# A change to a kernel

A Trainium2 kernel in raw Bass. Each change is traced through the code before it is run; then its result is given, and at the end why.

## The inputs

From the reference program:

~~~python
kernel_name = 'mk_perceiver_d2_seqx_r8_4ee57b'
~~~

The reference program's inputs, by name, type and shape:

~~~text
x: float32 [16, 64, 256]
ctx_512: float32 [16, 128, 64]
L0_xattn_Wq: float32 [2048, 256]
L0_xattn_w_kc_q: float32 [16, 128, 192]
L0_xattn_w_kc_kv: float32 [16, 128, 64]
L0_xattn_W_qr: float32 [16, 192, 64]
L0_xattn_W_kr: float32 [16, 64, 64]
L0_xattn_Wo: float32 [256, 2048]
L0_attn_c_attn_w: float32 [256, 768]
L0_attn_c_attn_b: float32 [768]
L0_attn_c_proj_w: float32 [256, 256]
L0_attn_c_proj_b: float32 [256]
L0_attn_cam_gate: float32 [128]
L0_attn_cam_w0: float32 [1]
L0_attn_cam_w1: float32 [1]
L0_ffn_w_gate: float32 [1024, 256]
L0_ffn_w_up: float32 [1024, 256]
L0_ffn_w_down: float32 [256, 1024]
L0_ffn_ln_weight: float32 [1024]
L1_xattn_Wq: float32 [2048, 256]
L1_xattn_w_kc_q: float32 [16, 128, 192]
L1_xattn_w_kc_kv: float32 [16, 128, 64]
L1_xattn_W_qr: float32 [16, 192, 64]
L1_xattn_W_kr: float32 [16, 64, 64]
L1_xattn_Wo: float32 [256, 2048]
L1_attn_W_Q: float32 [16, 256, 128]
L1_attn_b_Q: float32 [16, 128]
L1_attn_W_K: float32 [16, 256, 128]
L1_attn_b_K: float32 [16, 128]
L1_attn_W_V: float32 [16, 256, 128]
L1_attn_b_V: float32 [16, 128]
L1_attn_W_O: float32 [16, 128, 256]
L1_attn_b_O: float32 [256]
L1_ffn_w_gating: float32 [2, 256, 1024]
L1_ffn_w_linear: float32 [1024, 256]
~~~

## The kernel

This version passes the check below. Parts that the changes do not touch are left out, as marked.

~~~python
from contextlib import ExitStack
import numpy as np
import concourse.bass as bass
from concourse import mybir
ALU = mybir.AluOpType
ACT = mybir.ActivationFunctionType
AX = mybir.AxisListType
F32 = mybir.dt.float32
F16 = mybir.dt.float16
BF16 = mybir.dt.bfloat16
F8 = mybir.dt.float8e4
P = 128
B, S, D = 16, 64, 256
L, DC, DCQ, R, K = 128, 64, 192, 64, 128
H = 16
PAIRS = H // 2
TILES = B * S // P
CC = D // P
TH = TILES // 2
BH = B // 2
# ... lines 21 to 31 left out
def wait(eng, sem, value):
    if isinstance(value, int) and value <= 0:
        return
    eng.wait_ge(sem, value)
# ... lines 36 to 38 left out
def accumulate(nc, out, factors):
    last = len(factors) - 1
    for n, (lhs, rhs) in enumerate(factors):
        mm = nc.tensor.matmul(out, lhs, rhs, start=(n == 0), stop=(n == last))
    return mm
def split_factors(hi, lo, other_hi, other_lo):
    return [(hi, other_hi), (hi, other_lo), (lo, other_hi)]
def normalise_steps(nc, g, tag, first_bank=6, store=None, groups=((0, TH), (TH, TILES))):
    m = g.m
    moments_done, rstd_done = g.sem(f"{tag}_moments"), g.sem(f"{tag}_rstd")
    normed, turned = g.sem(f"{tag}_normed"), g.sem(f"{tag}_turned")
# ... lines 50 to 61 left out
        rows = slice(*groups[q])
# ... lines 63 to 66 left out
        rows = slice(*groups[q])
# ... lines 68 to 118 left out
def rotate_keys_steps(nc, g, own):
# ... lines 120 to 142 left out
    bank = [g.bank[k][:] for k in (6, 7)]
# ... lines 144 to 162 left out
    keys = Fields()
    keys.sync, keys.gpsimd, keys.tensor, keys.scalar, keys.vector = sync, gpsimd, tensor, scalar, vector
# ... lines 165 to 173 left out
def latent_query_steps(nc, g, tag, done, first_bank, products=1):
    m = g.m
    hi_done, lo_done = g.sem(f"{tag}_q_hi"), g.sem(f"{tag}_q_lo")
    HD = P // 2
# ... lines 178 to 183 left out
    def low(dve, n, u, half):
        dve.wait_ge(hi_done, 2 * (2 * n + half) + 2)
        src = g.bank[first_bank + half][:].rearrange("p (b s) -> p b s", b=BH)
        for e in range(2):
            at = (slice(half * BH, (half + 1) * BH), 2 * n + e)
# ... lines 189 to 193 left out
def prepare_attention_weights(nc, g, own):
    m, a = g.m, g.a
    raw = own.enter_context(nc.sbuf_tensor("raw_attn", [P, CC, 3 * D], F32))
# ... lines 197 to 243 left out
        after(nc.gpsimd.tensor_tensor(out=inverse[:], in0=m.ffn_mean[:], in1=minus_one[:], op=ALU.pow))
# ... lines 245 to 253 left out
def cross_project_plain(nc, g):
    m, a = g.m, g.a
    Q2 = DCQ // 2
    with ExitStack() as own:
        def sb(name, shape, dt):
            return own.enter_context(nc.sbuf_tensor(name, shape, dt))
# ... lines 260 to 277 left out
        LOADS = 6
        KEY_GROUPS = {1: (0, 1), PAIRS - 2: (2, 3)}
        prep = prepare_attention_weights(nc, g, own)
        keys = rotate_keys_steps(nc, g, own)
# ... lines 282 to 310 left out
        def _(pe):
# ... lines 312 to 341 left out
            def project(n, u, half):
# ... lines 343 to 346 left out
                factors = []
                for c in range(CC):
                    xs = [x[:, c, half * TH:(half + 1) * TH, :] for x in (m.xt_hi, m.xt_lo)]
# ... lines 350 to 428 left out
def cross_attention(nc, g, tag, ahead=None):
    m = g.m
    HP = PAIRS // 2
    with ExitStack() as own:
        def sb(name, shape, dt):
            return own.enter_context(nc.sbuf_tensor(f"{tag}_{name}", shape, dt))
        probs = [sb(f"probs{u}", [P, PAIRS, L], F32) for u in range(2)]
        probs_t = [sb(f"probs_t{u}", [P, PAIRS, P], F32) for u in range(2)]
        keys = [sb(f"keys{u}", [P, DC], F32) for u in range(2)]
# ... lines 438 to 444 left out
        turned, turn_kept = g.sem(f"{tag}_turned"), g.sem(f"{tag}_turn_kept")
        keys_kept = g.sem(f"{tag}_keys")
        mixed, mix_high, mix_kept = g.sem(f"{tag}_mixed"), g.sem(f"{tag}_mix_high"), g.sem(f"{tag}_mix_kept")
# ... lines 448 to 451 left out
        turn_bank = [g.bank[k][:].rearrange("p (n l) -> p n l", n=HP) for k in (2, 3)]
        mix_bank, out_bank = g.bank[4][:], g.bank[5][:, 0:D]
        mix_view = mix_bank.rearrange("p (n s) -> p n s", n=PAIRS)
# ... lines 455 to 459 left out
        def tile_loop(eng, step, after=lambda i: None):
# ... lines 461 to 470 left out
        def _(pe):
# ... lines 472 to 478 left out
            def score(j, u):
                for q in range(2):
                    wait(pe, exped, 2 * j + q - 3)
                    for n in range(HP):
                        at = 2 * (q * HP + n)
# ... lines 484 to 487 left out
            def mix(b, u):
# ... lines 489 to 495 left out
            def output(t, u, v):
# ... lines 497 to 499 left out
                for n in range(u * HP, (u + 1) * HP):
                    hi, lo = (c[v][:, n, :, :].rearrange("p b s -> p (b s)") for c in (ctx_hi, ctx_lo))
                    factors = split_factors(hi, lo, m.out_hi[:, n, :], m.out_lo[:, n, :])
# ... lines 503 to 549 left out
        def _(pool):
            def step(i, v, head, middle, tail):
                if not head:
                    return
                for u in range(2):
# ... lines 555 to 557 left out
                    for q in range(2):
                        at = slice(q * HP, (q + 1) * HP)
# ... lines 560 to 569 left out
        def _(dve):
            def invert(j, u, q):
                at = slice(q * HP, (q + 1) * HP)
# ... lines 573 to 575 left out
            def step(i, v, head, middle, tail):
                for u in range(2):
                    j, b = 2 * i + u, 2 * i + u - 2
                    for q in range(2):
                        if middle:
                            at = slice(q * HP, (q + 1) * HP)
# ... lines 582 to 586 left out
                    if head:
                        for q in range(2):
                            at = slice(q * HP, (q + 1) * HP)
# ... lines 590 to 611 left out
def self_attention_cam(nc, g, ln):
    m = g.m
    SCALE = 1.0 / float(np.sqrt(D // H))
    with ExitStack() as own:
        def sb(name, shape, dt=F32):
            return own.enter_context(nc.sbuf_tensor(f"sa_{name}", shape, dt))
# ... lines 618 to 621 left out
        probs_t = [sb(f"probs_t{w}", [P, P]) for w in range(2)]
# ... lines 623 to 628 left out
        qk_done, v_done = g.sem("sa_qk_done"), g.sem("sa_v_done")
        qk_kept, v_kept = g.sem("sa_qk_kept"), g.sem("sa_v_kept")
# ... lines 631 to 635 left out
        turned = [g.sem(f"sa_turned{w}") for w in range(2)]
        turn_kept = [g.sem(f"sa_turn_kept{w}") for w in range(2)]
        cam_done, cam_tanh, cam_kept = g.sem("sa_cam_done"), g.sem("sa_cam_tanh"), g.sem("sa_cam_kept")
        mixed, mix_kept = g.sem("sa_mixed"), g.sem("sa_mix_kept")
# ... lines 640 to 642 left out
        v_bank, out_bank = g.bank[1][:, 0:D], g.bank[5][:, 0:D]
        score_bank = [g.bank[2][:, w * P:(w + 1) * P] for w in range(2)]
        turn_bank = [g.bank[3][:, 0:P], g.bank[6][:, 0:P]]
        cam_bank = g.bank[4][:, 0:P]
        mix_bank = g.bank[7][:, 0:D].rearrange("p (c n) -> p c n", c=CC)
# ... lines 648 to 670 left out
        def _(pe):
# ... lines 672 to 675 left out
            def project_qk(i):
                wait(pe, qk_kept, i)
                for k in range(4):
                    factors = []
# ... lines 680 to 684 left out
            def project_v(i):
                wait(pe, v_kept, i)
                factors = []
# ... lines 688 to 737 left out
        def _(act):
# ... lines 739 to 742 left out
            def softmax_exp(w, t):
                act.wait_ge(maxed[w], t + 1)
                wait(act, turned[w], t)
                nc.scalar.activation(probs[w][:], masked[w][:], ACT.Exp, bias=neg_max[w][:], scale=-1.0,
                                     accum_out=total[w][:]).then_inc(exped[w], 1)
            def keep_turned(w, t, used):
                act.wait_ge(turned[w], t + 1)
                wait(act, used, t)
                nc.scalar.activation(probs_t[w][:], turn_bank[w], ACT.Copy).then_inc(turn_kept[w], 1)
            def step(i, u, head, tail, ahead):
# ... lines 753 to 770 left out
                if tail:
                    act.wait_ge(mixed, t + 1)
                    wait(act, out_done, t)
                    nc.scalar.activation(ctx_t[:], mix_bank, ACT.Copy).then_inc(mix_kept, 1)
            tile_loop(act, step)
        @block.vector
        def _(dve):
            dve.wait_ge(g.l0_loaded, 16 * L0_LOADS)
            nc.vector.scalar_tensor_tensor(layer_weight[:], m.cam_w1[:], 0.5, m.cam_w0[:],
                                           ALU.mult, ALU.add).then_inc(weighed, 1)
            dve.wait_ge(weighed, 2)
            nc.vector.tensor_scalar(sig[:], sig[:], 1.0, None, ALU.add).then_inc(weighed, 1)
# ... lines 783 to 786 left out
            def softmax_max(w, t):
# ... lines 788 to 791 left out
                nc.vector.tensor_tensor_reduce(
                    out=masked[w][:], in0=score_bank[w], in1=m.mask[:], scale=-SCALE, scalar=BIG,
                    op0=ALU.add, op1=ALU.min, accum_out=neg_max[w][:]).then_inc(maxed[w], 1)
# ... lines 795 to 800 left out
            def keep_qk(i, u):
                dve.wait_ge(qk_done, i + 1)
                wait(dve, scored[1], i - 1)
                nc.vector.tensor_tensor(qk[u][:], qk_bank, m.qk_bias[:].unsqueeze(2).broadcast_to([P, 4, P]),
                                        ALU.add).then_inc(qk_kept, 1)
            def keep_v(i, u):
                dve.wait_ge(v_done, i + 1)
                wait(dve, mixed, i - 1)
                nc.vector.tensor_tensor(v[u][:], v_bank, m.v_bias[:], ALU.add).then_inc(v_kept, 1)
            def step(i, u, head, tail, ahead):
# ... lines 811 to 833 left out
                if tail:
                    dve.wait_ge(out_done, t + 1)
                    dve.wait_ge(biased, 2)
                    nc.vector.tensor_tensor(m.x[:, t, :], m.x[:, t, :], out_bank,
                                            ALU.add).then_inc(added, 1)
# ... lines 839 to 841 left out
def ternary_ffn(nc, g):
    m = g.m
    FT, TWOS = FFN // P, TILES // 2
    with ExitStack() as own:
        def sb(name, shape, dt=F32):
            return own.enter_context(nc.sbuf_tensor(f"tf_{name}", shape, dt))
# ... lines 848 to 932 left out
        def _(act):
            def keep_x(q):
                act.wait_ge(x_turned, q + 1)
                nc.scalar.activation(x_t[:, :, q * TH:(q + 1) * TH, :], x_bank, ACT.Copy).then_inc(x_kept, 1)
# ... lines 937 to 942 left out
            def keep_h(t):
                act.wait_ge(h_turned, t + 1)
                wait(act, down_done, t - 1)
                nc.scalar.activation(h_t[t % 2][:], h_bank, ACT.Copy).then_inc(h_kept, 1)
# ... lines 947 to 962 left out
        def _(dve):
            def round_rows(q):
# ... lines 965 to 981 left out
                nc.vector.tensor_scalar(x_int[:, rows, :], rounded[:, rows, :], ROUND, QUANT_MAX,
                                        ALU.subtract, ALU.min).then_inc(x_ready, 1)
# ... lines 984 to 990 left out
            def mean_squares(k):
# ... lines 992 to 997 left out
                nc.vector.tensor_scalar(mean_sq[:, rows], mean_sq[:, rows], 1.0 / FFN, RMS_EPS,
                                        ALU.mult, ALU.add).then_inc(mean_done, 1)
            def round_h(k):
# ... lines 1001 to 1023 left out
                nc.vector.tensor_scalar(h_int[u][:], h[u][:], ROUND, QUANT_MAX,
                                        ALU.subtract, ALU.min).then_inc(h_ready, 1)
            def add(t):
                dve.wait_ge(down_done, t + 1)
                nc.vector.scalar_tensor_tensor(m.x[:, t, :], down_bank[t % 2], down_scale[:, t:t + 1],
                                               m.x[:, t, :], ALU.mult, ALU.add).then_inc(added, 1)
# ... lines 1030 to 1056 left out
def cross_project_rotary(nc, g):
    m, a = g.m, g.a
    QUADS, NCH, HALF = PAIRS // 2, 3, DCQ // 2
    UNITS = 2 * QUADS
    ORDER = (0, 2, 1)
    with ExitStack() as own:
        def sb(name, shape, dt=F32):
            return own.enter_context(nc.sbuf_tensor(f"r1_{name}", shape, dt))
# ... lines 1065 to 1071 left out
        turned = [sb(f"turned{r}", [P, 2, TH * P]) for r in range(3)]
        table_a, table_b = sb("table_a", [P, NCH, 2, S]), sb("table_b", [P, NCH, 2, S])
        loaded = g.r1_loaded
        tables, cleared = g.sem("r1_tables"), g.sem("r1_cleared")
# ... lines 1076 to 1086 left out
        LOADS, HD = 6, P // 2
# ... lines 1088 to 1095 left out
        def _(pool):
            for v in range(2):
                nc.gpsimd.memset(fold_outer[v][:], 0.0).then_inc(cleared, 1)
            ln.gpsimd(pool)
            for k in range(STEPS):
                pool.wait_ge(multiplied, 2 * k + 2)
                wait(pool, folded, k - 2)
                nc.gpsimd.tensor_tensor(out=turned[k % 3][:], in0=times_a[k % 2][:], in1=times_b[k % 2][:],
                                        op=ALU.add).then_inc(rotated, 1)
# ... lines 1105 to 1114 left out
        def _(pe):
# ... lines 1116 to 1125 left out
            def multiply_a(quad):
# ... lines 1127 to 1129 left out
                for w in range(2):
                    for c, p0, rows, h, f0 in A_PARTS:
                        at = w * HALF + f0
# ... lines 1133 to 1142 left out
            def big(k, w):
                unit, c = k // NCH, ORDER[k % NCH]
                quad, half = unit // 2, unit % 2
                if quad == 0 and k % NCH == 0 and w == 0:
                    pe.wait_ge(ln.ready, (half + 1) * ln.ready_count // 2)
# ... lines 1148 to 1151 left out
                factors = []
                for q in range(CC):
                    xs = [x[:, q, half * TH:(half + 1) * TH, :] for x in (m.xt_hi, m.xt_lo)]
                    ws = [t[quad % 2][:, q, w, c * P:(c + 1) * P] for t in (big_hi, big_lo)]
                    factors += split_factors(*ws, *xs)
                accumulate(nc, big_bank[index % 3], factors).then_inc(big_done, 1)
# ... lines 1158 to 1199 left out
        def _(act):
            def keep_g(quad, e):
# ... lines 1202 to 1204 left out
                for c in range(CC):
                    nc.scalar.activation(
                        big_hi[quad % 2][:, c, :, e * DCQ:(e + 1) * DCQ].rearrange("p w (h f) -> p w h f", h=2),
                        g_bank[c], ACT.Copy).then_inc(g_hi, 1)
            def keep_a(quad):
# ... lines 1210 to 1212 left out
                if quad < 2:
                    act.wait_ge(cleared, 2)
                nc.scalar.activation(fold_inner[v][:], a_bank[:, :, 1, :], ACT.Copy)
                for c, p0, rows, side in KEPT:
                    e = nc.scalar.activation(fold_outer[v][p0:p0 + rows, :, c // 2, side * DC:(side + 1) * DC],
                                             a_bank[p0:p0 + rows, :, c, :], ACT.Copy)
                e.then_inc(a_kept, 1)
            def keep_o(quad):
                act.wait_ge(o_done, quad + 1)
                nc.scalar.activation(m.out_hi[:, 2 * quad:2 * quad + 2, :], o_bank, ACT.Copy).then_inc(o_high, 1)
            def high(unit, side):
                act.wait_ge(folded, NCH * (unit + 1))
                n, half = 2 * (unit // 2) + side, unit % 2
                src = latent_bank[side][:].rearrange("p (b s) -> p b s", b=BH)
                for e in range(2):
                    nc.scalar.activation(m.q_stack[0:HD, half * BH:(half + 1) * BH, 2 * n + e, :],
                                         src[e * HD:(e + 1) * HD], ACT.Copy).then_inc(q_hi, 1)
# ... lines 1230 to 1249 left out
        def _(dve):
            def keep_g(quad, e):
                n = 2 * quad + e
                at = slice(e * DCQ, (e + 1) * DCQ)
                for c in range(CC):
                    dve.wait_ge(g_hi, CC * n + c + 1)
                    lo, hi = (t[quad % 2][:, c, :, at].rearrange("p w (h f) -> p w h f", h=2)
                              for t in (big_lo, big_hi))
                    ins = nc.vector.tensor_tensor(lo, g_bank[c], hi, ALU.subtract)
                ins.then_inc(g_lo, 1)
            def keep_o(quad):
                dve.wait_ge(o_high, quad + 1)
                pairs = slice(2 * quad, 2 * quad + 2)
                nc.vector.tensor_tensor(m.out_lo[:, pairs, :], o_bank, m.out_hi[:, pairs, :],
                                        ALU.subtract).then_inc(o_kept, 1)
            def rotate(k, w):
# ... lines 1266 to 1269 left out
                src = big_bank[index % 3].rearrange("p (b s) -> p b s", b=BH).unsqueeze(1)\
                    .broadcast_to([P, 2, BH, S])
                nc.vector.tensor_tensor(
                    (times_a, times_b)[w][k % 2][:].rearrange("p t (b s) -> p t b s", b=BH), src,
                    (table_a, table_b)[w][:, c].unsqueeze(2).broadcast_to([P, 2, BH, S]),
                    ALU.mult).then_inc(multiplied, 1)
            def low(unit, side):
                n, half = 2 * (unit // 2) + side, unit % 2
                dve.wait_ge(q_hi, 2 * (2 * unit + side) + 2)
                src = latent_bank[side][:].rearrange("p (b s) -> p b s", b=BH)
                for e in range(2):
                    at = (slice(half * BH, (half + 1) * BH), 2 * n + e)
                    nc.vector.tensor_tensor(m.q_stack[HD:P, at[0], at[1], :], src[e * HD:(e + 1) * HD],
                                            m.q_stack[0:HD, at[0], at[1], :], ALU.subtract).then_inc(q_lo, 1)
# ... lines 1284 to 1320 left out
def split_rotary_high(nc, g, act, n, f, trips):
    m = g.m
    act.wait_ge(g.ra_loaded[f % 2], 16 * trips)
    nc.scalar.activation(m.ra_w_hi[f][:], m.ra_raw[f % 2][:], ACT.Copy).then_inc(g.ra_w_high, 1)
def split_rotary_low(nc, g, pool, n, f):
    m = g.m
    pool.wait_ge(g.ra_w_high, n + 1)
    nc.gpsimd.tensor_tensor(out=m.ra_w_lo[f][:], in0=m.ra_raw[f % 2][:], in1=m.ra_w_hi[f][:],
                            op=ALU.subtract).then_inc(g.ra_split, 1)
# ... lines 1330 to 1341 left out
def self_attention_rotary(nc, g, ln):
    m, a = g.m, g.a
    SCALE = 1.0 / float(np.sqrt(P))
    HD = P // 2
    TP = TH // 2
    with ExitStack() as own:
        def sb(name, shape, dt=F32):
            return own.enter_context(nc.sbuf_tensor(f"ra_{name}", shape, dt))
        raw, bias, v_bias, wo = m.ra_raw, m.ra_bias, m.ra_v_bias, m.ra_wo
        cos, sin, mask, out_bias = m.ra_cos, m.ra_sin, m.ra_mask, m.ra_out_bias
        w_hi, w_lo = m.ra_w_hi, m.ra_w_lo
        direct = [[sb(f"direct{f}{k}", [P, TH, P]) for k in range(2)] for f in range(2)]
        crossed = [sb(f"crossed{k}", [P, TH, P]) for k in range(2)]
# ... lines 1355 to 1361 stand in the diff
        neg_max = [sb(f"neg_max{f}", [P, TH]) for f in range(2)]
        total = [sb(f"total{f}", [P, TH]) for f in range(2)]
        inverse = [sb(f"inverse{f}", [P, TH]) for f in range(2)]
        loaded, bias_loaded, v_bias_loaded, tables = g.ra_loaded, g.ra_bias_loaded, g.ra_v_bias_loaded, g.ra_tables
        biased, w_split, w_high = g.sem("ra_biased"), g.ra_split, g.ra_w_high
        qk_done, v_done, v_kept = g.sem("ra_qk_done"), g.sem("ra_v_done"), g.sem("ra_v_kept")
        crossing, roped = g.sem("ra_crossing"), g.sem("ra_roped")
# ... lines 1369 to 1375 stand in the diff
        summed, added = g.sem("ra_summed"), g.sem("ra_added")
        qk_bank = [g.bank[0], g.bank[1]]
# ... lines 1378 to 1384 stand in the diff
        def unit_loop(eng, step):
            for n in range(4):
                step(n, n % 4, 0, 0)
            with eng.Fori(1, H // 4) as i:
                for f in range(4):
# ... lines 1390 to 1397 left out
        def stages(n):
            if not isinstance(n, int):
# ... lines 1400 to 1402 left out
        def _(sp):
            def load_bias(n):
# ... lines 1405 to 1407 left out
                sp.dma_start(bias[v][:], a["l1_attn_b"][n % H]).then_inc(bias_loaded[v], 16)
            def load_v_bias(n):
                v = n % 2
                sp.wait_ge(v_bias_loaded[v], 16 * (n // 2))
                sp.wait_ge(mix_kept, n - 1)
                sp.dma_start(v_bias[v][:], a["l1_attn_bv"][n % H]).then_inc(v_bias_loaded[v], 16)
# ... lines 1414 to 1418 left out
                if 2 <= n - 2 < UNITS:
                    load_bias(n - 2)
                if 2 <= n - 5 < UNITS:
                    load_v_bias(n - 5)
            for k, name in enumerate(("l1_gate", "l1_up", "l1_down")):
# ... lines 1424 to 1430 stand in the diff
                nc.gpsimd.tensor_tensor(out=m.x[:, rows, :], in0=m.x[:, rows, :],
                                        in1=out_bias[:].unsqueeze(1).broadcast_to([P, TH, D]),
                                        op=ALU.add).then_inc(biased, 1)
            def step(n, f, i, half):
                project, score, mix, out = stages(n)
                e = f % 2
                if project:
                    for k in range(2):
                        pool.wait_ge(crossing, 2 * n + k + 1)
                        nc.gpsimd.tensor_tensor(out=direct[e][k][:], in0=direct[e][k][:],
                                                in1=crossed[k][:], op=ALU.add).then_inc(roped, 1)
                if score:
                    pool.wait_ge(inverted, n)
                    nc.gpsimd.tensor_tensor(out=probs[1 - e][:], in0=probs[1 - e][:],
                                            in1=inverse[1 - e][:].unsqueeze(2).broadcast_to([P, TH, S]),
                                            op=ALU.mult).then_inc(normed, 1)
                if not isinstance(n, int) or n + 2 < UNITS:
                    split_rotary_low(nc, g, pool, n + 2, (f + 2) % 4)
                if isinstance(n, int) and n in (H, UNITS - 4):
                    pool.wait_ge(tables, 64)
                    add_bias(0 if n == H else 1)
                if isinstance(n, int) and n < 4:
                    heads = slice(n * HQ, (n + 1) * HQ)
                    pool.wait_ge(wo_high, n + 1)
                    nc.gpsimd.tensor_tensor(out=wo_lo[:, heads, :], in0=wo[:, heads, :], in1=wo_hi[:, heads, :],
                                            op=ALU.subtract).then_inc(wo_low, 1)
            unit_loop(pool, step)
        @block.tensor
        def _(pe):
            def project_to(n, f, rows, k):
                wait(pe, crossing, 2 * n + k - 1)
                factors = []
                for c in range(CC):
                    xs = [x[:, c, rows, :] for x in (m.xt_hi, m.xt_lo)]
                    factors += split_factors(w_hi[f][:, k, c, :], w_lo[f][:, k, c, :], *xs)
                accumulate(nc, qk_bank[k][:], factors).then_inc(qk_done, 1)
            def output(n, e, half):
                pe.wait_ge(mix_kept, n - 2)
                pe.wait_ge(wo_low, 1 if isinstance(n, int) and n < 4 else 4)
                first, last = (isinstance(n, int) and (n - 3) % H == at for at in (0, H - 1))
# ... lines 1471 to 1473 left out
                head = (n - 3) % H if isinstance(n, int) else n - 3 - half * H
                for q in range(TP):
                    for k in range(2):
                        hi, lo = (z[1 - e][:, 2 * q + k, :] for z in (z_hi, z_lo))
                        factors = split_factors(hi, lo, wo_hi[:, head, :], wo_lo[:, head, :])
                        for j, (lhs, rhs) in enumerate(factors):
                            mm = nc.tensor.matmul(out_bank[q][:, k, :], lhs, rhs,
                                                  start=(first and k == 0 and j == 0),
                                                  stop=(last and j == len(factors) - 1), skip_group_check=True)
                mm.then_inc(summed, 1)
            def step(n, f, i, half):
                project, score, mix, out = stages(n)
                e = f % 2
                rows = slice(half * TH, (half + 1) * TH)
                if isinstance(n, int) and n == H:
                    pe.wait_ge(ln.ready, ln.ready_count)
# ... lines 1490 to 1495 stand in the diff
                    for t in range(TH):
                        for b in range(2):
                            at, k = slice(b * S, (b + 1) * S), t % 2
                            mm = nc.tensor.matmul(score_bank[k * HD:(k + 1) * HD, t - k + b, :], direct[1 - e][0][:, t, at],
# ... lines 1500 to 1509 stand in the diff
                                                 m.ident[:])
                    mm.then_inc(turned, 1)
                if isinstance(n, int) and n == 2:
                    for k in (2, 3):
# ... lines 1514 to 1535 stand in the diff
        def _(act):
            def step(n, f, i, half):
                project, score, mix, out = stages(n)
                e = f % 2
                if not isinstance(n, int) or n + 2 < UNITS:
                    wait(act, v_done, n - 1)
                    split_rotary_high(nc, g, act, n + 2, (f + 2) % 4, 2 * i + f // 2 + 2)
# ... lines 1543 to 1554 stand in the diff
                    for t in range(TH):
                        ins = nc.scalar.activation(probs[1 - e][:, t, :], masked[1 - e][:, t, :], ACT.Exp,
                                                   bias=neg_max[1 - e][:, t:t + 1], scale=-1.0,
                                                   accum_out=total[1 - e][:, t:t + 1])
                    ins.then_inc(exped, 1)
                if project:
                    act.wait_ge(v_done, n + 1)
                    wait(act, mixed, n - 3)
                    nc.scalar.activation(v_sb[f][:], v_bank, ACT.Copy).then_inc(v_kept, 1)
                if mix:
# ... lines 1565 to 1572 stand in the diff
                if isinstance(n, int) and n < 4:
                    act.wait_ge(g.ra_wo_loaded, 16)
                    heads = slice(n * HQ, (n + 1) * HQ)
                    nc.scalar.activation(wo_hi[:, heads, :], wo[:, heads, :], ACT.Copy).then_inc(wo_high, 1)
            unit_loop(act, step)
        @block.vector
        def _(dve):
            def rope(n, e, trips, k):
# ... lines 1581 to 1585 left out
                for dst, lo, out_lo, table, rows in (
                        (direct[e][k], 0, 0, cos, P), (crossed[k], HD, 0, sin, HD),
                        (crossed[k], 0, HD, sin, HD)):
                    ins = nc.vector.scalar_tensor_tensor(
                        dst[out_lo:out_lo + rows].rearrange("p t (b s) -> p (t b) s", b=2),
                        src[lo:lo + rows], bias[e][lo:lo + rows, k:k + 1],
                        table[lo:lo + rows].unsqueeze(1).broadcast_to([rows, BH, S]),
                        ALU.add, ALU.mult)
                ins.then_inc(crossing, 1)
            def step(n, f, i, half):
                project, score, mix, out = stages(n)
# ... lines 1597 to 1602 stand in the diff
                    dve.wait_ge(scored, n)
                    nc.vector.scalar_tensor_tensor(masked[1 - e][:], score_bank, -SCALE,
                                                   mask[:, 0:S].unsqueeze(1).broadcast_to([P, TH, S]),
                                                   ALU.mult, ALU.add).then_inc(limited, 1)
                    dve.wait_ge(limited, n)
                    nc.vector.tensor_reduce(neg_max[1 - e][:], masked[1 - e][:], AX.X, ALU.min).then_inc(maxed, 1)
                if project:
                    rope(n, e, 2 * i + f // 2 + 1, 1)
                if isinstance(n, int) and n == 0:
                    ln.statistics(dve, 1)
                if isinstance(n, int) and n == 1:
                    ln.scale(dve, 1)
                if isinstance(n, int) and n >= 3 and (n - 3) % H == H - 1:
                    dve.wait_ge(biased, (n - 3) // H + 1)
                    dve.wait_ge(summed, n - 2)
                    for q in range(TP):
                        at = slice((n - 3) // H * TH + 2 * q, (n - 3) // H * TH + 2 * q + 2)
                        nc.vector.tensor_tensor(m.x[:, at, :], m.x[:, at, :], out_bank[q],
                                                ALU.add).then_inc(added, 1)
                if score:
# ... lines 1623 to 1633 stand in the diff
            dve.wait_ge(tables, 64)
            unit_loop(dve, step)
def gated_ffn_fp8(nc, g):
    m, a = g.m, g.a
    FT = FFN // P
    with ExitStack() as own:
        def sb(name, shape, dt=F32):
            return own.enter_context(nc.sbuf_tensor(f"gf_{name}", shape, dt))
# ... lines 1642 to 1655 left out
        def store_x8(turn, k):
            return nc.scalar.activation(x8[:, :, 2 * k:2 * k + 2, :], turn, ACT.Copy, saturate=False)
# ... lines 1658 to 1662 left out
        block = own.enter_context(nc.Block())
# ... lines 1664 to 1681 left out
        def _(pe):
            def step(i, u):
                v = 1 - u
                if has(i, 0):
                    for q in range(2):
                        cols = slice(q * 512, (q + 1) * 512)
                        wait(pe, gate_kept, 2 * (i - 1) + q + 1)
                        accumulate(nc, gate_bank[q], [(x8[:, c, i, :], w8[0][:, c, cols])
                                                      for c in range(CC)]).then_inc(gated, 1)
                        wait(pe, up_kept, 2 * (i - 1) + q + 1)
                        accumulate(nc, up_bank[q], [(x8[:, c, i, :], w8[1][:, c, cols])
                                                    for c in range(CC)]).then_inc(upped, 1)
                if has(i, 3):
                    pe.wait_ge(h_kept, i - 2)
                    wait(pe, down_kept, i - 3)
                    accumulate(nc, down_bank, [(h8[v][:, c, :], w8[2][:, c, :])
# ... lines 1698 to 1710 left out
        def _(act):
            def step(i, u):
                v = 1 - u
                if has(i, 0):
                    for q in range(2):
                        act.wait_ge(upped, 2 * i + q + 1)
                        wait(act, multiplied, 2 * (i - 2) + q + 1)
                        nc.scalar.activation(up[u][:, q, :], up_bank[q], ACT.Copy).then_inc(up_kept, 1)
# ... lines 1719 to 1721 left out
                if has(i, 3):
                    act.wait_ge(down_done, i - 2)
                    wait(act, added, i - 4)
                    nc.scalar.activation(down[v][:], down_bank, ACT.Copy).then_inc(down_kept, 1)
            for k in range(3):
                act.wait_ge(g.gf_loaded, 48)
                nc.scalar.activation(w8[k][:].rearrange("p a b -> p (a b)"), m.gf_raw[:, k, :], ACT.Copy,
# ... lines 1729 to 1732 left out
        def _(dve):
            def step(i, u):
# ... lines 1735 to 1752 left out
                if has(i, 4):
                    dve.wait_ge(down_kept, i - 3)
                    nc.vector.tensor_tensor(m.x[:, i - 4, :], m.x[:, i - 4, :], down[u][:],
                                            ALU.add).then_inc(added, 1)
            ln.vector(dve)
            tile_loop(dve, step)
def build_program(nc, a):
    with ExitStack() as ctx:
        def sb(name, shape, dt=F32):
            return ctx.enter_context(nc.sbuf_tensor(name, shape, dt))
        bank = [ctx.enter_context(nc.psum_tensor(f"bank{k}", [P, 512], F32)) for k in range(8)]
        m = Fields()
        m.x = sb("x_res", [P, TILES, D])
        m.xt_hi, m.xt_lo = sb("xt_hi", [P, CC, TILES, P], F16), sb("xt_lo", [P, CC, TILES, P], F16)
        m.kcos, m.ksin = sb("kcos_sb", [P, DC]), sb("ksin_sb", [P, DC])
        m.ident, m.ident_h = sb("ident_sb", [P, P]), sb("ident_h_sb", [P, P], BF16)
        m.minus_half = sb("minus_half", [P, 1])
        m.kv2 = sb("kv2", [P, B, 2, DC])
        m.kvt_hi, m.kvt_lo = sb("kvt_hi", [P, B, L], F16), sb("kvt_lo", [P, B, L], F16)
        m.all_stats, m.all_moments = sb("all_stats", [P, TILES, 6]), sb("all_moments", [P, TILES, 2])
        m.all_var, m.all_rstd = sb("all_var", [P, TILES]), sb("all_rstd", [P, TILES])
        m.all_xn = sb("all_xn", [P, TILES, D])
        m.wq = [sb(f"wq{u}", [P, 2, D]) for u in range(2)]
        m.wkr = [sb(f"wkr{u}", [R, 2, DC]) for u in range(2)]
        m.wkv = [sb(f"wkv{u}", [P, 2, DC]) for u in range(2)]
        m.wo = [sb(f"wo{u}", [P, 2, D]) for u in range(2)]
        m.wkcq1 = [sb(f"wkcq1{u}", [P, 2, DCQ]) for u in range(2)]
        m.wqr1 = [sb(f"wqr1{u}", [R, 2, DCQ]) for u in range(2)]
        g = Fields()
        g.m, g.a, g.bank = m, a, bank
        layer_sems = []
        def sem(name):
            layer_sems.append(nc.alloc_semaphore(name=name))
            return layer_sems[-1]
        g.sem = sem
        g.fixed = g.sem("fixed")
        g.passed = ctx.enter_context(nc.semaphore("passed"))
        g.r1_loaded = [ctx.enter_context(nc.semaphore(f"r1_loaded{u}")) for u in range(2)]
        g.ra_loaded = [ctx.enter_context(nc.semaphore(f"ra_loaded{v}")) for v in range(2)]
        g.ra_bias_loaded = [ctx.enter_context(nc.semaphore(f"ra_bias_loaded{v}")) for v in range(2)]
        g.ra_v_bias_loaded = [ctx.enter_context(nc.semaphore(f"ra_v_bias_loaded{v}")) for v in range(2)]
        g.ra_tables, g.ra_wo_loaded = (ctx.enter_context(nc.semaphore(f"ra_{n}")) for n in ("tables", "wo_loaded"))
        g.ra_w_high, g.ra_split = (ctx.enter_context(nc.semaphore(f"ra_{n}")) for n in ("w_high", "split"))
        g.gf_loaded = ctx.enter_context(nc.semaphore("gf_loaded"))
        with ExitStack() as layer:
            def lb(name, shape, dt=F32):
                return layer.enter_context(nc.sbuf_tensor(f"l0_{name}", shape, dt))
# ... lines 1800 to 1802 left out
            m.v_bias, m.proj_bias = lb("v_bias", [P, D]), lb("proj_bias", [P, D])
# ... lines 1804 to 1809 left out
            m.q_stack = layer.enter_context(nc.sbuf_tensor("l0_q_stack", [P, B, H, S], F16))
            m.out_hi = layer.enter_context(nc.sbuf_tensor("l0_out_hi", [P, PAIRS, D], F16))
            m.out_lo = layer.enter_context(nc.sbuf_tensor("l0_out_lo", [P, PAIRS, D], F16))
# ... lines 1813 to 1822 left out
        m.ra_bias, m.ra_v_bias = ([sb(f"ra_{n}{v}", [P, w]) for v in range(2)] for n, w in (("bias", 2), ("v_bias", 1)))
        m.ra_cos, m.ra_sin, m.ra_mask = sb("ra_cos", [P, S]), sb("ra_sin", [P, S]), sb("ra_mask", [P, P])
        m.ra_out_bias, m.ra_wo = sb("ra_out_bias", [P, D]), sb("ra_wo", [P, H, D])
        with ExitStack() as layer:
            m.q_stack = layer.enter_context(nc.sbuf_tensor("l1_q_stack", [P, B, H, S], F16))
            m.out_hi = layer.enter_context(nc.sbuf_tensor("l1_out_hi", [P, PAIRS, D], F16))
            m.out_lo = layer.enter_context(nc.sbuf_tensor("l1_out_lo", [P, PAIRS, D], F16))
# ... lines 1830 to 1834 left out
def shape_tables():
# ... lines 1836 to 1838 left out
    half = DC // 2
    block = np.arange(P) // S
# ... lines 1841 to 1843 left out
    ksin[:, :half] *= -1.0
    first = np.arange(2 * DCQ) % (DCQ // 2)
    second = first + DCQ // 2
    q = np.repeat(angles(S, DCQ), 2, axis=1)
    qcos, qsin = (t.astype(np.float32).T for t in (np.cos(q), np.sin(q)))
    qtable_a, qtable_b = (np.stack(t, axis=1).reshape(-1, P, 2, S).transpose(1, 0, 2, 3)
                          for t in ((qcos[first], qsin[second]), (-qsin[first], qcos[second])))
    r = np.concatenate([angles(S, P)] * 2, axis=1).T
    rsin = np.sin(r)
    rsin[P // 2:] *= -1.0
    row = np.arange(P)
    causal = np.where(row[None, :] <= (row % S)[:, None], 0.0, 1e30).astype(np.float32)
# ... lines 1856 to 1864 left out
def laid_out(inputs):
# ... lines 1866 to 1868 left out
    put("x", np.asarray(inputs["x"]).reshape(B * S, D))
    put("ctx", np.asarray(inputs["ctx_512"]))
# ... lines 1871 to 1880 left out
    bias = np.asarray(inputs["L0_attn_c_attn_b"])
    put("l0_qk_bias", bias[:2 * D].reshape(4, P).T)
    put("l0_v_bias", bias[2 * D:])
# ... lines 1884 to 1911 left out
def kernel(**inputs):
# ... lines 1913 to 1918 left out
    a["out"] = nc.dram_tensor("out_dram", (B * S, D), F32, kind="ExternalOutput").ap()
    build_program(nc, a)
    r = launch(nc, [{f"{name}_dram": v for name, v in arrays.items()}], core_ids=[0])
    return r.results[0]["out_dram"].reshape(B, S, D)
~~~

## The check

Each version is built for the chip and then run in the instruction-level simulator with its race detector on. The run must end, and the outputs must be finite and agree with the reference within bounds. A version can fail by a data race, a semaphore race, a deadlock, NaN or inf, wrong values, a read of memory that it has not written, or a refusal by the build. The simulator fills memory that was never written with NaN and refuses most reads of bytes that still belong to an earlier tile.

## Change 1, to the kernel above

~~~diff
--- before.py
+++ after.py
@@ -1355,7 +1355,7 @@
         v_sb = [sb(f"v{f}", [P, TH, P]) for f in range(4)]
         masked = [sb(f"masked{f}", [P, TH, S]) for f in range(2)]
         probs = [sb(f"probs{f}", [P, TH, S]) for f in range(2)]
-        probs_t = sb("probs_t", [P, TH, 2, S])
+        probs_t = sb("probs_t", [P, TH, S])
         z_hi = [sb(f"z_hi{f}", [P, TH, P], F16) for f in range(2)]
         z_lo = [sb(f"z_lo{f}", [P, TH, P], F16) for f in range(2)]
         wo_hi, wo_lo = sb("wo_hi", [P, H, D], F16), sb("wo_lo", [P, H, D], F16)
@@ -1369,7 +1369,7 @@
         scored, limited, maxed = g.sem("ra_scored"), g.sem("ra_limited"), g.sem("ra_maxed")
         exped = g.sem("ra_exped")
         inverted, normed = g.sem("ra_inverted"), g.sem("ra_normed")
-        turned, turn_kept, cleared = g.sem("ra_turned"), g.sem("ra_turn_kept"), g.sem("ra_cleared")
+        turned, turn_kept = g.sem("ra_turned"), g.sem("ra_turn_kept")
         mixed, z_high, mix_kept = g.sem("ra_mixed"), g.sem("ra_z_high"), g.sem("ra_mix_kept")
         wo_high, wo_low = g.sem("ra_wo_high"), g.sem("ra_wo_low")
         HQ = H // 4
@@ -1378,7 +1378,7 @@
         v_bank = g.bank[2][:].rearrange("p (t n) -> p t n", t=TH)
         score_bank = g.bank[3][:, 0:TH * S].rearrange("p (t n) -> p t n", t=TH)
         turn_bank = g.bank[4][:, 0:TH * S]
-        mix_bank = g.bank[5][:]
+        mix_bank = [g.bank[4 + b][:, 0:TH * S].rearrange("p (t s) -> p t s", t=TH) for b in range(2)]
         out_bank = [g.bank[k][:].rearrange("p (t n) -> p t n", t=2) for k in (6, 7)]
         block = own.enter_context(nc.Block())
         UNITS = 2 * H
@@ -1424,7 +1424,6 @@
                 sp.dma_start(m.gf_raw[:, k, :], a[name]).then_inc(g.gf_loaded, 16)
         @block.gpsimd
         def _(pool):
-            nc.gpsimd.memset(probs_t[:], 0.0).then_inc(cleared, 1)
             ln.rstd(pool, 1)
             def add_bias(half):
                 rows = slice(half * TH, (half + 1) * TH)
@@ -1490,6 +1489,7 @@
                 if project:
                     pe.wait_ge(w_split, n + 1)
                     project_to(n, f, rows, 0)
+                    project_to(n, f, rows, 1)
                 if score:
                     pe.wait_ge(roped, 2 * n)
                     wait(pe, limited, n - 1)
@@ -1500,10 +1500,17 @@
                                                   direct[1 - e][1][:, t, at], start=True, stop=True)
                     mm.then_inc(scored, 1)
                 if project:
-                    project_to(n, f, rows, 1)
+                    wait(pe, v_kept, n)
+                    for t in range(TH):
+                        factors = []
+                        for c in range(CC):
+                            xs = [x[:, c, half * TH + t, :] for x in (m.xt_hi, m.xt_lo)]
+                            factors += split_factors(*xs, w_hi[f][:, 2, c, :], w_lo[f][:, 2, c, :])
+                        mm = accumulate(nc, v_bank[:, t, :], factors)
+                    mm.then_inc(v_done, 1)
                 if mix:
                     pe.wait_ge(normed, n - 1)
-                    wait(pe, turn_kept, n - 2)
+                    wait(pe, mix_kept, n - 2)
                     for q in range(TP):
                         mm = nc.tensor.transpose(turn_bank[:, q * P:(q + 1) * P],
                                                  probs[e][:, 2 * q:2 * q + 2, :].rearrange("p t n -> p (t n)"),
@@ -1514,22 +1521,13 @@
                         ln.transpose(pe, k)
                 if out:
                     output(n, e, half)
-                if project:
-                    wait(pe, v_kept, n)
-                    for t in range(TH):
-                        factors = []
-                        for c in range(CC):
-                            xs = [x[:, c, half * TH + t, :] for x in (m.xt_hi, m.xt_lo)]
-                            factors += split_factors(*xs, w_hi[f][:, 2, c, :], w_lo[f][:, 2, c, :])
-                        mm = accumulate(nc, v_bank[:, t, :], factors)
-                    mm.then_inc(v_done, 1)
                 if mix:
                     pe.wait_ge(turn_kept, n - 1)
-                    wait(pe, mix_kept, n - 2)
                     for t in range(TH):
-                        mm = nc.tensor.matmul(mix_bank[:, t * P:(t + 1) * P], v_sb[(f + 2) % 4][:, t, :],
-                                              probs_t[:, t, :, :].rearrange("p b s -> p (b s)"),
-                                              start=True, stop=True)
+                        for b in range(2):
+                            keys = slice(b * HD, (b + 1) * HD)
+                            mm = nc.tensor.matmul(mix_bank[b][:, t, :], v_sb[(f + 2) % 4][keys, t, :],
+                                                  probs_t[keys, t, :], start=True, stop=True)
                     mm.then_inc(mixed, 1)
             unit_loop(pe, step)
         @block.scalar
@@ -1543,12 +1541,8 @@
                 if mix:
                     act.wait_ge(turned, n - 1)
                     wait(act, mixed, n - 2)
-                    if isinstance(n, int) and n == 2:
-                        act.wait_ge(cleared, 1)
-                    for b in range(2):
-                        at = slice(b * HD, (b + 1) * HD)
-                        ins = nc.scalar.activation(probs_t[at, :, b, :], turn_bank[at].rearrange("p (a s) -> p a s", a=TH), ACT.Copy)
-                    ins.then_inc(turn_kept, 1)
+                    nc.scalar.activation(probs_t[:].rearrange("p t s -> p (t s)"), turn_bank,
+                                         ACT.Copy).then_inc(turn_kept, 1)
                 if score:
                     act.wait_ge(maxed, n)
                     wait(act, turned, n - 2)
@@ -1565,8 +1559,10 @@
                     act.wait_ge(mixed, n - 1)
                     wait(act, summed, n - 3)
                     act.wait_ge(v_bias_loaded[e], 16 * (2 * i + f // 2))
-                    nc.scalar.activation(z_hi[e][:].rearrange("p t n -> p (t n)"), mix_bank,
-                                         ACT.Identity, bias=v_bias[e][:]).then_inc(z_high, 1)
+                    for b in range(2):
+                        ins = nc.scalar.activation(z_hi[e][:, :, b * S:(b + 1) * S], mix_bank[b],
+                                                   ACT.Identity, bias=v_bias[e][:])
+                    ins.then_inc(z_high, 1)
                 if isinstance(n, int) and n == 2:
                     for k in (2, 3):
                         ln.high(act, k)
@@ -1597,6 +1593,13 @@
                 e = f % 2
                 if project:
                     rope(n, e, 2 * i + f // 2 + 1, 0)
+                if out:
+                    dve.wait_ge(z_high, n - 2)
+                    for b in range(2):
+                        lo, hi = (z[1 - e][:, :, b * S:(b + 1) * S] for z in (z_lo, z_hi))
+                        ins = nc.vector.scalar_tensor_tensor(lo, mix_bank[b], v_bias[1 - e][:], hi,
+                                                             ALU.add, ALU.subtract)
+                    ins.then_inc(mix_kept, 1)
                 if score:
                     wait(dve, exped, n - 2)
                     dve.wait_ge(tables, 64)
@@ -1623,11 +1626,6 @@
                     dve.wait_ge(exped, n)
                     wait(dve, normed, n - 2)
                     nc.vector.reciprocal(inverse[1 - e][:], total[1 - e][:]).then_inc(inverted, 1)
-                if mix:
-                    dve.wait_ge(z_high, n - 1)
-                    nc.vector.scalar_tensor_tensor(z_lo[e][:].rearrange("p t n -> p (t n)"), mix_bank,
-                                                   v_bias[e][:], z_hi[e][:].rearrange("p t n -> p (t n)"),
-                                                   ALU.add, ALU.subtract).then_inc(mix_kept, 1)
                 if isinstance(n, int) and n == 2:
                     for k in (2, 3):
                         ln.low(dve, k)
~~~

### Trace

1. The diff, hunk by hunk.
- `probs_t` shrinks from `[P, TH, 2, S]` to `[P, TH, S]`.
- Semaphore `cleared` is dropped, with the GpSimd memset and the ScalarE wait on it.
- `mix_bank` becomes two views, banks 4 and 5, columns `0:TH * S`. `turn_bank` stays in bank 4.
- PE: `project_to(n, f, rows, 1)` moves before the scores, and the V projection moves before the transposes. The transposes wait on `mix_kept, n - 2` instead of `turn_kept, n - 2`. The mix becomes two matmuls per `t`, on partitions `keys`, and loses its own `mix_kept` wait.
- ScalarE: one copy into `probs_t`, two activations into `z_hi`.
- VectorE: the `z_lo` block moves from the `mix` stage to the `out` stage of the next step, index `1 - e`.

2. Numbers. TILES = 8, TH = 4, TP = 2, S = 64, HD = 64, UNITS = 32. `TH * S` = 256 fp32 = 1 KiB per partition, inside one bank. `mix_bank[0]` and `turn_bank` are the same bytes, bank 4 columns 0:256. The body of `stages` is left out. The wait values (`scored, n`; `turned, n - 1`; `summed, n - 2`) fit score of unit n-1, mix of unit n-2 and output of unit n-3.

3. Shapes and values. The score matmul writes partitions `k * HD`, slot `t - k + b`. The transpose of slots 2q, 2q+1 puts (b, key) on partitions and (k, query) on columns q·128 onward. Column t·64 + s then holds tile t = 2q + k, query s, so the view `p (t s)` matches. The mix for t = 3, b = 1 takes `v_sb[...][64:128, 3, :]` (64 by 128) and `probs_t[64:128, 3, :]` (64 by 64), and writes 128 partitions by 64 columns at bank 5 columns 192:256. ScalarE places that at `z_hi[e][:, 3, 64:128]`, the (b s) order that `output` uses. Both operands start at the same partition, 0 or 64. The single copy writes every byte of `probs_t`, so no zero fill is needed.

4. Do two row tiles meet in one bank? The Trainium skill, page "PSUM — Partial Sum Buffer", states that different row tiles may not write one bank at the same time without synchronisation. Rows 0:64 write bank 4 only and rows 64:128 write bank 5 only. The transposes into bank 4 finish before the mix, through `turned`, the copy and `pe.wait_ge(turn_kept, n - 1)`. Each matmul has `start=True, stop=True`, so no accumulation group is left open.

5. Is the b = 0 stream complete when `mixed` rises? The increment sits on the last matmul, t = 3, b = 1. The Trainium skill, page "TensorE: Matmul & The Clock Gate", states that matmuls finish in program order, tiled ones included, so one increment on the last is sound.

6. Bank 4 through its cycle.
- Step 2: transposes (wait value 0, skipped), `turned` = 1. ScalarE copy, `turn_kept` = 1. PE mix, `mixed` = 1. ScalarE reads banks 4 and 5, `z_high` = 1.
- Step 3: VectorE `dve.wait_ge(z_high, n - 2)` = 1, reads both banks, `mix_kept` = 1. PE transposes wait for `mix_kept` ≥ 1.
- Step 17: VectorE waits `z_high` ≥ 15, raised in step 16; PE waits `mix_kept` ≥ 15.
- Step 33, the last mix: PE waits `mix_kept` ≥ 31. Step 34: VectorE waits `z_high` ≥ 32 and `output` waits `mix_kept` ≥ 32.

ScalarE and VectorE never read one unit's mix result together, as `z_high` separates them. In `z_hi` and `z_lo` the increment sits on the second of two instructions on a FIFO queue, the two writing disjoint columns.

7. Removed waits. Is the old `turn_kept, n - 2` still implied? `mix_kept` ≥ n-2 follows `z_high`, `mixed` and `turn_kept` ≥ n-2 of step n-1, which covers it. The mix's own `mix_kept` wait now stands earlier in the same PE step under the same `if mix`, so bank 5 is covered too. `probs_t` is overwritten only after `wait(act, mixed, n - 2)`.

8. Deadlock from the moved VectorE block? In step 3 VectorE first runs `rope(3, …, 0)`, needing PE's first projection of step 3. That waits `crossing` ≥ 5, raised in step 2. The added second projection waits `crossing` ≥ 2n+1-1 = 6, the last rope of step 2, also earlier. Then VectorE needs `z_high` ≥ 1 from ScalarE's step 2, which needs `mixed` 1, `v_done` 3, `maxed` 2 and `summed` n-3 (skipped), all from step 2 or before. PE reaches its `mix_kept` wait after the scores and V. The scores need `roped` ≥ 6 and `limited` ≥ 2, both step 2 work, and V needs `v_kept` ≥ 3 from ScalarE's step 2. In step 17 ScalarE's step 16 needs `summed` ≥ 13, from PE step 15. No wait points forward past the block. The waits inside `rope` are left out.

9. The earlier V projection. `wait(pe, v_kept, n)` still guards `v_bank` against the copy of step n-1. `v_sb[f]` is rewritten after `wait(act, mixed, n - 3)`; its last reader is the mix of step n-2, which raises `mixed` to n-3. `w_hi[f]` is released by `wait(act, v_done, n - 1)`, and `v_done` still follows both projections of that unit.

10. `z_lo[1 - e]` and `v_bias[1 - e]`. In step 3, e = 1, so buffer 0, the one ScalarE wrote in step 2 with e = 0. Is the old `z_lo` still being read? In step 5 buffer 0 was last read by `output` of step 3 (`summed` = 1). `z_high` ≥ 3 comes from ScalarE's step 4 after `wait(act, summed, n - 3)` = 1, which orders it. The bias reload for unit 2 waits `mix_kept` ≥ 1, the count raised after unit 0's read, still one increment per unit. ScalarE needs that load in step 4 and VectorE raises the count in step 3. The operand mix is one PSUM tensor, one SBUF tensor and one pointer scalar, all from partition 0.

11. Other users of banks 4 and 5. `ln.transpose(pe, k)` runs in step 2 between the transposes and the mix. Its banks come from `first_bank=6` by default, and the call is left out. Bank 4 was already busy at that point and bank 5 right after it, and the change adds no new bank. `ln.low` stays in VectorE's step 2, before the new block of step 3. If `wait` receives a register value inside `Fori`, it issues `wait_ge`, with positive counts there.

12. Weighing. No fault follows from the printed lines. The riskiest new access is the transpose overwriting bank 4 while unit n-3's mix result is still being read, and `wait(pe, mix_kept, n - 2)` closes it. The reverse case, the mix overwriting the transposed probabilities, is closed by `pe.wait_ge(turn_kept, n - 1)`. The remaining exposure lies in the 64-row matmuls beside full-array ones and in the lines left out. The forecast is a pass.

Verdict before the run: it passes the check (chance of passing: 80 in 100).

### Result

The version passed the check. It also gave the right result on a Trainium2 chip.

## Why change 1 passed

A near version failed with a data race:

~~~text
PsumBankConflict: PSUM bank conflict (core 0): PE WRITE(bank45) and the earlier PE WRITE(bank45) both use PSUM bank 4, partitions 0-31, and nothing orders them: the earlier instruction is PE instruction #2623 and engine PE is only synchronized with PE instructions through #2614. PSUM collision: two Tensor Engine matmuls from different row tiles (stationary operands at SBUF partitions 0 and 64, tiling mode 64x128) write the same PSUM bank quadrant (partitions 0-127 and 0-127) without ordering. The PE array runs different row tiles of one tiling mode concurrently; on trn2 this is NRT error 1004 (PSUM_COLLISION) at 4 or more fp32 columns per matmul and silently wrong sums at 1-2 columns.
[cut]
~~~

From that version to this one (the hunks that bear on the fault; 4 others are left out):

~~~diff
--- before.py
+++ after.py
@@ -1379,6 +1379,5 @@
         score_bank = g.bank[3][:, 0:TH * S].rearrange("p (t n) -> p t n", t=TH)
         turn_bank = g.bank[4][:, 0:TH * S]
-        mix_bank = g.two_banks[:, :, 0:2 * P].rearrange("p q (k b s) -> p q k b s", k=2, b=2)
-        mix_view = g.two_banks[:, :, 0:2 * P]
+        mix_bank = [g.bank[4 + b][:, 0:TH * S].rearrange("p (t s) -> p t s", t=TH) for b in range(2)]
         out_bank = [g.bank[k][:].rearrange("p (t n) -> p t n", t=2) for k in (6, 7)]
         block = own.enter_context(nc.Block())
@@ -1525,8 +1524,8 @@
                 if mix:
                     pe.wait_ge(turn_kept, n - 1)
-                    for k in range(2):
-                        for q, b in ((0, 0), (1, 1), (0, 1), (1, 0)):
-                            t, keys = 2 * q + k, slice(b * HD, (b + 1) * HD)
-                            mm = nc.tensor.matmul(mix_bank[:, q, k, b, :], v_sb[(f + 2) % 4][keys, t, :],
+                    for t in range(TH):
+                        for b in range(2):
+                            keys = slice(b * HD, (b + 1) * HD)
+                            mm = nc.tensor.matmul(mix_bank[b][:, t, :], v_sb[(f + 2) % 4][keys, t, :],
                                                   probs_t[keys, t, :], start=True, stop=True)
                     mm.then_inc(mixed, 1)
~~~

The change splits the mix into two 64-row matmuls per tile, with `keys = slice(b * HD, (b + 1) * HD)`. Their stationary operands start at SBUF partitions 0 and 64, so they are different row tiles, and each writes 128 PSUM partitions. The Trainium skill, page "PSUM — Partial Sum Buffer", states that different row tiles may not write one bank at once unless software orders them. Program order on PE does not.

The line that holds is `mix_bank = [g.bank[4 + b][:, 0:TH * S]...`: the bank follows `b`, so rows 0:64 write only bank 4 and rows 64:128 only bank 5.

The near version wrote `mix_bank[:, q, k, b, :]`, where the bank follows `q`. In its order `((0, 0), (1, 1), (0, 1), (1, 0))`, both `(0, 0)` and `(0, 1)` reach bank 4 with no wait between them. The message reports "PSUM bank 4" and "stationary operands at SBUF partitions 0 and 64", likely such a pair. Disjoint columns do not help. Message and page agree on error 1004 at 4 or more columns; these matmuls write 64.

The shared use of bank 4 with `turn_bank` is ordered by `pe.wait_ge(turn_kept, n - 1)` and `wait(pe, mix_kept, n - 2)`.

The trace in hindsight. The forecast was right. Step 4 decided it: it cited the row-tile rule and matched each row tile to its own bank.

Step 12 ranked the transpose over bank 4 as riskiest; the near version's run points to the bank choice of step 4 instead. Steps 2, 8 and 11 rested on left-out lines: the body of `stages`, the waits inside `rope`, and the banks of `ln.transpose`, taken from the default `first_bank=6`. The simulator pass settles these for the check. The chip run gave the right result with 64-row matmuls beside full-array ones, which answers step 12's doubt for that run.

To carry over. When a matmul is split into pieces of one tiling mode whose stationary operands start at different SBUF partitions (0 and 64) and whose outputs share a quadrant, check that the PSUM bank index follows the row tile, or that a wait or an explicit drain separates the writes. Alternating the issue order or using disjoint columns of one bank does not order them.
